# A change to a kernel

A Trainium2 kernel in raw Bass. Each change is traced through the code before it is run; then its result is given, and at the end why.

## The kernel

This version passes the check below. Parts that the changes do not touch are left out, as marked.

~~~python
from contextlib import ExitStack
import concourse.bass as bass
from concourse import mybir
F32 = mybir.dt.float32
F32R = mybir.dt.float32r
F16 = mybir.dt.float16
I32 = mybir.dt.int32
ALU = mybir.AluOpType
ACT = mybir.ActivationFunctionType
AX = mybir.AxisListType
P = 128
D = 512
B = 8
S = 512
# ... lines 15 to 17 left out
HD = 32
LAT = 128
E = 16
# ... lines 21 to 26 left out
NG = 4
NU = B * NG
# ... lines 29 to 37 left out
COLS = {"kv": (0, LAT), "q": (LAT, LAT), "r": (2 * LAT, 2 * HD)}
WEIGHTS = 4 * FI + 2 * D
# ... lines 40 to 42 left out
LATE = [(e_, n) for e_ in range(E) if GROUP[e_] > 3 for n in range(2)]
# ... lines 44 to 49 left out
        self.eng, self.seen = eng, {}
    def wait_ge(self, sem, value):
        if self.seen.get(sem.name, 0) < value:
            self.eng.wait_ge(sem, value)
            self.seen[sem.name] = value
# ... lines 55 to 60 left out
class Carve:
    def __init__(self, room):
        self.room, self.at = room, 0
    def __call__(self, shape, dtype=F32):
# ... lines 65 to 67 left out
        a = self.room[0:shape[0], self.at:self.at + size]
        self.at += size
# ... lines 70 to 95 left out
def norm_order(kind, b):
    return ([("stat", kind, b, i) for i in range(4)] + [("aggr", kind, b), ("root", kind, b)]
            + [("scale", kind, b, i) for i in range(4)] + [("residual", b, i) for i in range(4) if kind == "y"])
def half_order(u):
    return [("half", u, "k"), ("half", u, "q"), ("send", u)]
def normalise_order(u):
    return [("total", u), ("invert", u), ("divide", u), ("round", u), ("low", u)]
# ... lines 103 to 107 left out
FIRST_STEP = {
        "rest": (1, 1, 1, 2, 1, 2, 2, 3, 3, 5, 5, 5, 7, 7, 5, 8, 9, 9, 5, 7, 8, 10, 11, 9, 9, 9, 10, 10, 10, 10, 10, 10, 11, 12),
        "prepare": (26,),
        "early": (12, 13, 14, 14, 15, 15, 15, 16, 16, 17, 19, 19, 19, 19, 20, 20, 21, 21, 22, 22, 23, 23, 23, 25, 28, 30),
# ... lines 112 to 114 left out
STEP = {"split up": (5, 17, 17, 25, 26, 26, 36, 40), "split h": (43, 43, 44, 44), "last values0": 9, "total0": 8, "invert0": 9,
# ... lines 116 to 127 left out
START_STEP = {"turn": (3, 5, 7, 9), "tops": (0, 0, 0, 1, 2, 3, 5, 6, 7, 9, 10, 11, 13, 14, 15, 16), "rows": 31, "k": 0, "q": 1}
# ... lines 129 to 134 left out
def beside_order(u):
    b, g = u // NG, u % NG
    at = []
    def put(name, items):
        where = START_STEP[name] if u == 0 and name in START_STEP else STEP[f"{name}{g}"]
        at.extend(((32 * u + n, 1), x) for n, x in zip(where if isinstance(where, tuple) else [where] * len(items), items))
    if g == 0 and b:
        at.append(((32 * u, -1), ("again", b - 1)))
    if u == NU - 5:
        at.append(((32 * u, -1), ("early su",)))
    if u == NU - 2:
        at.append(((32 * u, -1), ("early hT",)))
        at.extend(((32 * u + n, 1), ("split up", i)) for i, n in enumerate(STEP["split up"]))
        at.extend(((32 * u + n, 1), ("split h", 0, k)) for k, n in enumerate(STEP["split h"]))
    for step in range(16):
        at.append(((32 * u + 2 * step, 0), ("scores", u) + divmod(step, 4)))
    if u + 1 < NU:
        due = START_STEP["tops"] if u == 0 else STEP[f"tops{g}"]
        for n in range(16):
            at.append(((32 * u + 2 * next(step for step in range(16) if due[step] > n), 2), ("top", u + 1) + divmod(n, 4)))
        put("rows", [("rows", u + 1)])
    put("values", [("values", u, i) for i in range(3)])
    if g >= 3 and b + 1 < B:
        put("qr", [("qr", b + 1, 0)])
    if g == 0 and b:
        put("qr", [("qr", b, 1)])
    if u:
        put("last values", [("values", u - 1, 3), ("keep", u - 1)])
        for x in ("total", "invert", "divide"):
            put(x, [(x, u - 1)])
        wait = 3 if u == NU - 3 else 9 if u == NU - 1 else 0
# ... lines 166 to 174 stand in the diff
        if b + 1 < B:
            put("turn", [("turn", b + 1, k) for k in range(4)])
        if b:
            put("project", [("project", b - 1, i) for i in range(4)])
    elif g == 1:
        if b + 1 < B:
            put("proj", [("proj", b + 1, w) for w in ("kv", "q")])
        if b:
            put("y", norm_order("y", b - 1))
    elif g == 2:
        if b + 1 < B:
            put("r", [("proj", b + 1, "r")])
        if b + 2 < B:
            put("r", [("load", b + 2)])
        if b:
            put("h", norm_order("h", b - 1))
    else:
        if b + 1 < B:
            put("v", [("v", b + 1, i) for i in range(4)])
        if b + 2 < B:
            put("n", norm_order("n", b + 2))
        if b:
            put("turn2", [("turn2", b - 1, k) for k in range(4)])
            put("route", [("route", b - 1)])
            put("fold", [("fold", b - 1)])
    return at
# ... lines 201 to 211 stand in the diff
def shared_order(b, step, take):
    out = []
    for i in range(8):
        out.append(("up", b, i))
        if b == 0 and i >= 2:
            out.append(("split down", i - 2))
        if b == FIRST and i < 4:
            out.append(("round up", 4 + i))
        if b == FIRST and 1 <= i <= 4:
            out += [("round down", 2 * i - 2), ("round down", 2 * i - 1)]
        out += step(i)
    if b == 0:
        out += [("split down", i) for i in (6, 7)]
    if b + 1 < B and b + 1 != FIRST:
        out += [("split h", b + 1, k) for k in range(4)]
    for i in range(4):
        out.append(("down", b, i))
        out += step(8 + i)
        out += take(b, i)
    return out
def first_order():
    at = []
    for name, items in (("rest", sum(after_order(B - 1), [])), ("prepare", [("prepare",)]),
                        ("early", [("choose early", 2)] * 26), ("late", [("choose late", 2)] * 34), ("weights", [("weights", 1)]),
                        ("invert", [("invert rows", n) for n in range(NCHUNK)] + [("index",)]),
                        ("spread", [("spread", n) for n in range(NCHUNK)]),
                        ("fetch", [("weights", 2)] + [("fetch", i) for i in range(4)] + [("move", i) for i in range(3)]
                         + [("fetch", i) for i in range(4, 7)] + [("weights", 3)])):
        at += zip(FIRST_STEP[name], items)
    beside = [x for _, x in sorted(at, key=lambda y: y[0])]
    due = sorted(n for n, _ in at)
    steps = [0]
    def step(n):
        steps[0] += 1
        more = []
        while due and due[0] < steps[0]:
            due.pop(0)
            more.append(beside.pop(0))
        return more
    out = [("load sd",)] + normalise_order(NU - 1)
# ... lines 252 to 254 left out
OVER = {LAST - 5: [("reload up", 0), ("reload up", 1)], LAST - 3: [("reload up", 2), ("reload up", 3), ("reload down",)],
        LAST - 1: [("split h", FIRST, k) for k in range(3)], LAST: [("split h", FIRST, 3)] + [("round up", i) for i in range(1, 4)]}
LATE_AT = {i: n for n, i in enumerate((0, 1, 2, 3, 5, 6, 7, 9, 10, 11))}
def experts_order():
    out = []
    for i in range(NTILE + 3):
        if i < NTILE:
            out.append(("e turn", i))
            if i == LAST:
                out.append(("reload h",))
            if i + 7 < NTILE:
                out.append(("fetch", i + 7))
            if i + 3 < NTILE:
                out.append(("move", i + 3))
        if 0 <= i - 2 < NTILE:
            out.append(("e rest", i - 2))
        if 0 <= i - 1 < NTILE:
            out.append(("e up", i - 1))
        if i in LATE_AT:
            out.append(("late weights", LATE_AT[i]))
        if 0 <= i - 2 < NTILE:
            out.append(("e turn2", i - 2))
        if i == LAST + 1:
            out.append(("round up", 0))
        if 0 <= i - 3 < NTILE:
            out.append(("e down", i - 3))
        if 0 <= i - 1 < NTILE:
            out.append(("e cast", i - 1))
# ... lines 283 to 290 left out
def combine_order():
    out = [("gather", n) for n in range(R)] + [("next h",)]
    added, scaled, side = [], [], []
    def settle():
        more = []
        for t in scaled:
            more.append(("finish", t))
            if PLACE[t] + R < NT:
                more.append(("gather", PLACE[t] + R))
# ... lines 300 to 303 left out
    def step(n):
        more = settle()
        if side and n < 8 and (n % 2 and n + 2 * len(side) > 7 or n == 6 and len(side) > 1):
            t = side.pop(0)
            more.append(("add", t))
            added.append(t)
        return more
    def take(b, i):
        t = 4 * b + i
        added.append(t)
# ... lines 314 to 321 left out
FILLS = ("turn", "proj", "half", "v", "total", "project", "turn2", "route", "fold", "bias")
class Sems:
    def __init__(self, make):
# ... lines 325 to 333 left out
        self.set, self.small, self.rope = make("pool_set"), make("dve_step"), make("rope_done")
        self.var = {k: make(f"var_{k}") for k in KINDS}
        self.off = {k: make(f"off_{k}") for k in KINDS}
        self.root = make("root_step")
        self.dT = make("dT_done")
        self.apart, self.apart_lo, self.plant_hi = (make(n) for n in ("apart_full", "apart_low", "plant_high"))
        self.scaled = {k: make(f"scaled_{k}") for k in KINDS}
        self.x1, self.hi = make("x1_done"), make("kq_high")
        self.top, self.max, self.rows = make("top_full"), make("max_done"), make("max_rows_step")
# ... lines 343 to 363 left out
def attention_room(K, tile):
    K.xt = tile([P, 4, D])
    K.wdl = tile([P, 4, WD], F32R)
    K.wdh = tile([P, 4, WD], F32R)
    K.ch = tile([P, 2, S], F32R)
    K.cl = tile([P, 2, S], F32R)
    K.wul = tile([P, 3, D], F32R)
    K.wuh = tile([P, 3, D], F32R)
    K.KR = tile([P, 2, 4, S], F32R)
    K.pe = tile([2 * HD, S])
    K.pt = tile([P, NP, S])
    stacks = tile([P, RS, 2, 4, S], F32R)
    K.Kc, K.Qc = ([stacks[:, (z + 1) % RS, n] for z in range(RS)] for n in range(2))
    K.kq = tile([P, 4, S], F32R)
    K.krx = tile([P, 2, S], F32R)
    K.QR = tile([P, 2, S], F32R)
    K.v = tile([P, VS, 4, P])
    K.xnT = tile([P, 4, S], F32R)
    K.cxl = tile([P, NG, S], F32R)
    K.wol = tile([P, 4, D], F32R)
    K.acc = tile([P, 4, S])
    K.rden = tile([P, S])
    K.krq = K.rden[0:2 * HD, :]
    K.woh = tile([P, 4, D], F32R)
    K.cxh = tile([P, NG, S], F32R)
    K.bo = tile([P, D])
    K.rwT = tile([P, 4, HD])
    K.fold = tile([P, E])
    K.bdkv = tile([P, 1])
    K.bdq = tile([P, 1])
    K.br = tile([2 * HD, 1])
    K.buk = tile([P, NG])
    K.buq = tile([P, NG])
    K.buv = tile([P, NG])
    K.ones = tile([P, HD])
    K.mhalf = tile([P, 4])
    K.dr = tile([P, S // HD])
    K.stats = {"n": tile([P, 4, 6])}
    K.mv = {"n": tile([P, 4, 2])}
    K.nw = {"n": tile([P, 5, 4])}
    both = tile([P, 2, 4, 6]), tile([P, 2, 4, 2]), tile([P, 2, 5, 4])
    for n, kind in enumerate("yh"):
        K.stats[kind], K.mv[kind], K.nw[kind] = (t[:, n] for t in both)
    K.mx = tile([P, 4, HD])
    K.mt = tile([P, 4, HD])
    K.yb = tile([P, 4, D])
    K.xb = tile([P, 4, D])
    K.kqs = [K.yb.bitcast(F32R) if u == 1 else K.kq for u in range(NU)]
    K.parts = K.xb[:, 0, :]
    K.w0, K.w0h, K.w0l = K.yb[:, 3, 0:2 * P], K.cxh[:, 0, 0:2 * P], K.cxh[:, 1, 0:2 * P]
    K.b0 = tile([P, 2])
    K.picks = K.acc[0:4, :, :]
def shared_room(K, tile):
    K.xnl = tile([P, 4, D], F32R)
    K.wd = tile([P, 4, WD])
    tile([P, 4 * WD + 4 * S])
    K.wu = tile([P, 3, D])
    tile([P, 3 * D + (8 + NP + 1 + 8 * RS + 4 + 2 + 2 + VS) * S])
    K.hs = tile([P, 4, S])
    K.cx = tile([P, NG, S])
    K.wo = tile([P, 4, D])
def ffn_room(K, tile):
    K.su = tile([P, 4, SI])
    K.fhT = tile([P, 2, 4, S])
    K.far = tile([P, 2, S])
    K.fso = tile([P, 2, D])
    K.sd = tile([P, 8, D])
    K.faT = tile([P, 8, S])
    K.w = tile([P, E, WEIGHTS])
    K.te = tile([1, NTILE + 1], I32)
    K.sl1 = tile([P, NT], I32)
    K.sl2 = tile([P, NT], I32)
    K.g1 = tile([P, NT])
    K.g2 = tile([P, NT])
    K.tok = tile([P, NT])
    K.row = tile([P, P])
    K.count = tile([P, NTILE])
    K.slots = [(tile([P, NT]), tile([P, NT])) for _ in range(2)]
    K.idx = tile([P, NTILE], I32)
    K.edh = tile([P, 2, 2, D], F32R)
    K.edl = [tile([P, 2, D], F32R)]
    K.eaTl = tile([P, 2, FI], F32R)
def split_room(K, tile):
    K.sul = tile([P, 4, SI], F32R)
    K.raw = tile([P, 4, S])
    K.hTh = tile([P, 4, S], F32R)
    K.hTl = tile([P, 4, S], F32R)
    K.sdl = tile([P, 8, D], F32R)
    K.aTh = tile([P, 8, S], F32R)
    K.suh = tile([P, 4, SI], F32R)
    K.sdh = tile([P, 8, D], F32R)
    K.aTl = tile([P, 8, S], F32R)
    K.ar = tile([P, 2, S])
    K.sq = tile([P, 2, S])
    K.ya, K.yc, K.x1, K.sh = (tile([P, R, D]) for _ in range(4))
    K.cstats = tile([P, R, 6])
    K.cmv = tile([P, R, 1, 2])
    K.crw = tile([P, R, 5, 1])
def second_room(K, tile):
    tile([P, 9 * 4 * S])
    K.su2 = tile([P, 4, SI])
    K.sd2 = tile([P, 8, D])
def part_room(K, tile):
    tile([P, 29 * S])
    K.edl.append(tile([P, 2, D], F32R))
    tile([P, 2 * S])
    K.eaTh = tile([P, 2, FI], F32R)
# ... lines 471 to 473 left out
    K.hot = tile([P, HOT, CHUNK, P], F16)
    K.tile = tile([P, HOT, CHUNK, NTILE], F16)
def choose_room(K):
    tile = Carve(K.w[:, PLACES[4]:, :].rearrange("p e n -> p (e n)"))
    K.sc, K.s, K.msk, K.eq, K.oh1, K.oh2, K.A, K.cum, K.cu2, K.tmp = (tile([P, NT, E]) for _ in range(10))
    K.tot = tile([P, NT, E])
    K.gs, K.gm = tile([P, NT, 4]), tile([P, NT, 4])
    K.p4 = [tile([P, NT * 4, 2]) for _ in range(2)]
    K.q4 = [tile([P, NT * 4]) for _ in range(3)]
    K.cmx, K.den = tile([P, NT]), tile([P, NT])
    K.whole = tile([P, NT]).bitcast(I32)
    K.nte = tile([P, 2, E])
    K.cst = tile([P, E])
    K.low, K.upp = tile([P, 4, 4]), tile([P, 4, 4])
    K.k128 = tile([P, NT])
    K.tid = tile([P, NTILE + 1])
    K.big = tile([P, E * NT])
    K.tbig = tile([1, NTILE + 1, E])
    K.eb = tile([P, E])
    K.tri, K.onesf = tile([P, P]), tile([P, P])
    K.tef, K.tec = tile([1, NTILE + 1]), tile([1, NTILE + 1])
    K.ntv = tile([P, E])
# ... lines 496 to 499 left out
    K.ht = room[0]
    K.hx = K.fhT[:, 0]
    K.eyo = [K.faT[:, k, :] for k in HOME]
    K.hTt = K.fso
    K.eav = K.far[:, :, FI:]
    K.ear = K.far[:, :, 0:FI]
    K.flat = K.w.rearrange("p e n -> p (e n)")
def part(w, i, a, b):
    return w, i, a, b
def load_expert(e, K, ins, e_, half):
    if half == 0:
# ... lines 511 to 514 left out
def tensor_program(e, K, Z):
# ... lines 516 to 539 left out
    def proj(b, what):
        at, n = COLS[what]
# ... lines 542 to 544 left out
        for k in range(4):
# ... lines 546 to 550 left out
            weight = [t[:, k, at:at + n] for t in (K.wdh, K.wdl)]
# ... lines 552 to 555 left out
    def v(b, i):
        bank = begin("v", b, i)
        drained("proj", b, "kv")
        w.wait_ge(Z.set, 6)
        latent = [[t[:, 0, i * P:(i + 1) * P]] for t in (K.ch, K.cl)]
        thrice(e, bank[:], latent, [[t[:, 2, :]] for t in (K.wuh, K.wul)]).then_inc(*end("v", b, i))
    def half(u, what):
        b, g = u // NG, u % NG
        n = 0 if what == "k" else 1
        bank = begin("half", u, what)
        drained("proj", b, "q" if n else "kv")
        w.wait_ge(Z.set, 6)
        weight = [[t[:, n, g * P:(g + 1) * P]] for t in (K.wuh, K.wul)]
        thrice(e, bank[:], weight, [[t[:, n, :]] for t in (K.ch, K.cl)]).then_inc(*end("half", u, what))
    def plant(what):
        n = 0 if what == "k" else 1
        drained("proj", 0, "q" if n else "kv")
        w.wait_ge(Z.w_lo, 2)
        weight = [[t[:, n * P:(n + 1) * P]] for t in (K.w0h, K.w0l)]
        thrice(e, SC[n][:], weight, [[t[:, n, :]] for t in (K.ch, K.cl)]).then_inc(Z.apart, 1)
    def bias():
        bank = begin("bias")
        w.wait_ge(Z.w2, 7 * 16)
        w.wait_ge(Z.w3, 4 * 16)
        for g in range(NG):
            t = e.matmul(bank[:], K.buv[:, g:g + 1].broadcast_to([P, P]), K.wo[:, g, :], start=g == 0, stop=g == 3)
        t.then_inc(*end("bias"))
    def top(u, j, i):
        z, n = u % RS, 16 * u + 4 * j + i
        if n >= 3:
            w.wait_ge(Z.max, n - 2)
        if u == 0:
# ... lines 588 to 594 stand in the diff
        b, z, n = u // NG, u % RS, 16 * u + 4 * i + j
        if n >= 2:
            w.wait_ge(Z.exp, n - 1)
        w.wait_ge(Z.stack[z], stacked(u))
        e.matmul(SC[n % 2][:], K.Kc[z][:, j, i * P:(i + 1) * P], K.Qc[z][:, j, :], start=True, stop=False)
        w.wait_ge(Z.rows, 2 * u + 2)
        if b:
            w.wait_ge(Z.KR[b % 2], repeated(b))
        else:
            w.wait_ge(Z.plant_hi, 11)
        w.wait_ge(Z.QR[u % 2], 2 * 16 * (b + 1))
        w.wait_ge(Z.set, 5)
        e.matmul(SC[n % 2][:], K.KR[0:68, b % 2, j, i * P:(i + 1) * P], K.QR[0:68, u % 2, :],
                 start=False, stop=True).then_inc(Z.score, 1)
    def values(u, i):
        b, g = u // NG, u % NG
        drained("v", b, i)
        if u:
            w.wait_ge(Z.kept, u)
        for j in range(4):
            n = 16 * u + 4 * i + j
            w.wait_ge(Z.exp, n + 1)
            t = e.matmul(CT[HD * j:HD * j + HD, :], K.v[:, u % VS, i, HD * j:HD * j + HD], K.pt[:, n % NP, :],
                         start=i == 0, stop=i == 3)
        t.then_inc(Z.pv, 1)
    def total(u):
        bank = begin("total", u)
        w.wait_ge(Z.set, 1)
        for j in range(4):
            w.wait_ge(Z.acc, 12 * u + 8 + j + 1)
# ... lines 625 to 651 left out
    def up(b, i):
# ... lines 653 to 657 left out
        if b == 0:
            w.wait_ge(Z.exp, 16 * NU)
# ... lines 660 to 668 left out
                w.wait_ge(Z.su2_hi, i + 1)
            else:
                w.wait_ge(Z.su_lo, i + 1)
            w.wait_ge(Z.h_lo if c else Z.h_hi, 4 * b + k + 1)
            t = e.matmul(bank[:], (K.sul if a else K.suh)[:, k, cut], (K.hTl if c else K.hTh)[:, k, :], start=m == 0, stop=m == 11)
        t.then_inc(Z.up, 1)
    def down(b, i):
        n = 4 * b + i
        bank = K.DN[n % 2]
        cut = slice(i * P, (i + 1) * P)
        if n >= 2:
            w.wait_ge(Z.so, n - 1)
        if n < 2:
            w.wait_ge(Z.max, 16 * NU)
        if b == FIRST:
            w.wait_ge(Z.yo, NTILE)
        pairs = [(a, c, k) for k in range(8) for a, c in ((0, 0), (0, 1), (1, 0))]
        for m, (a, c, k) in enumerate(pairs):
            w.wait_ge(Z.aT_lo if a else Z.aT_hi, 8 * b + k + 1)
            if c == 0 and b < FIRST:
                w.wait_ge(Z.sd_hi, k + 1)
            elif c == 0:
                w.wait_ge(Z.sd2_hi, k + 1)
            else:
                w.wait_ge(Z.sd_lo, k + 1)
            t = e.matmul(bank[:], (K.aTl if a else K.aTh)[:, k, cut], (K.sdl if c else K.sdh)[:, k, :], start=m == 0, stop=m == 23)
        t.then_inc(Z.dn, 1)
    def totals():
        w.wait_ge(Z.A, 1)
        w.wait_ge(Z.cc, 7 * 16)
        w.wait_ge(Z.kept, NU)
# ... lines 700 to 706 stand in the diff
        if late == n:
            totals()
        late += 1
    late = 0
    def spread(m):
        z = m % HOT
        w.wait_ge(Z.pair, 2 * (m + 1))
        if m == 0:
            drained("fold", B - 1)
            drained("route", B - 1)
        for n in range(CHUNK):
            t = e.matmul(K.T2[0][:, 0:NTILE], K.hot[:, z, n, :], K.tile[:, z, n, :],
                         start=m == 0 and n == 0, stop=m == NCHUNK - 1 and n == CHUNK - 1)
        t.then_inc(Z.inv, 1)
    reg = {}
    def e_up(i):
        z = i % 2
        w.wait_ge(Z.hTt, i + 1)
        w.wait_ge(Z.te, 1)
        for n in range(GROUP[min(i, E - 1)] + 1):
            w.wait_ge(Z.ew[n], 16 * 2 * GROUP.count(n))
        if i >= 2:
            w.wait_ge(Z.ear, i - 1)
        else:
            w.wait_ge(Z.sq, 8 * FIRST)
        reg[i] = e.value_load(K.te[0:1, i:i + 1], min_val=0, max_val=(E - 1) * WEIGHTS)
        for k in range(4):
            t = e.matmul(K.UP[z][:, 0:FI], K.hTt[:, z, k * P:(k + 1) * P], K.flat[:, bass.ds(reg[i] + k * FI, FI)],
                         start=k == 0, stop=k == 3)
        t.then_inc(Z.eu, 1)
    def e_turn2(i):
# ... lines 738 to 757 left out
    stages = {"turn": turn, "proj": proj, "v": v, "half": half, "plant": plant, "bias": bias, "top": top, "scores": scores,
              "values": values, "total": total, "project": project, "turn2": turn2, "route": route, "fold": fold, "up": up,
              "down": down, "choose late": lambda n: choose(0), "spread": spread, "e up": e_up, "e turn2": e_turn2,
              "e down": e_down}
    for name, *at in K.order:
        if name in stages:
            stages[name](*at)
def vector_program(e, K, Z):
# ... lines 766 to 790 left out
    def aggr(kind, b):
        if b:
            w.wait_ge(Z.off[kind], 2 * b)
# ... lines 794 to 796 left out
    def split_w(what):
# ... lines 798 to 805 left out
    def root(kind, b):
# ... lines 807 to 814 left out
        w.wait_ge(Z.root, 1)
# ... lines 816 to 823 left out
        e.tensor_tensor(nw[:, 3, :], mv[:, :, 0], r, ALU.mult).then_inc(Z.off[kind], 1)
        e.tensor_scalar(nw[:, 4, :], r, -1.0, None, ALU.mult).then_inc(Z.off[kind], 1)
    def turn(b, k):
        apart = b == 0 and k >= 2
        bank = K.SC[k - 2] if apart else begin("turn", b, k)
        if apart:
            w.wait_ge(Z.apart, k - 1)
        w.wait_ge(Z.xn_hi, 4 * b + k + 1)
        blocks = lambda t: t.rearrange("p (i s) -> p i s", s=P)
        t = e.tensor_tensor(K.xnl[:, :, k * P:(k + 1) * P], blocks(bank[:]), blocks(K.xnT[:, k, :]), ALU.subtract)
        if apart:
            t.then_inc(Z.apart_lo, 1)
        else:
            t.then_inc(*end("turn", b, k))
    def proj(b, what):
        if what != "r":
            n, bias_ = (0, K.bdkv) if what == "kv" else (1, K.bdq)
            bank = begin("proj", b, what)
            w.wait_ge(Z.c_hi, 2 * b + n + 1)
            e.scalar_tensor_tensor(out=K.cl[:, n, :], in0=bank[:], scalar=bias_[:], in1=K.ch[:, n, :], op0=ALU.add,
                                   op1=ALU.subtract).then_inc(*end("proj", b, what))
            return
        z = b % 2
        bank = begin("proj", b, "r")
        w.wait_ge(Z.w1b, 8 * 16)
        if b:
            w.wait_ge(Z.rope, 3 * b)
            w.wait_ge(Z.cx, NG * (b - 1) + 2)
        e.scalar_tensor_tensor(out=K.krq, in0=bank[0:2 * HD, :], scalar=K.br[:], in1=K.pe[:],
                               op0=ALU.add, op1=ALU.mult).then_inc(*end("proj", b, "r"))
        n = K.fill["proj", b, "r"]
        w.wait_ge(Z.free[n % 2], n // 2 + 1)
        if b >= 2:
# ... lines 857 to 863 stand in the diff
                w.wait_ge(Z.QR[y], 2 * 16 * (b - 1))
        e.tensor_copy(K.krx[0:64, z, :], K.krq).then_inc(Z.rope, 1)
        if b:
            rope_low(b)
    def rope_low(b=0):
        z = b % 2
        w.wait_ge(Z.rope, 3 * b + 1)
        e.tensor_tensor(K.krx[64:128, z, :], K.krq, K.krx[0:64, z, :], ALU.subtract).then_inc(Z.rope, 2)
    def half(u, what):
        g = u % NG
        n, bias_ = (0, K.buk) if what == "k" else (1, K.buq)
        bank = begin("half", u, what)
        w.wait_ge(Z.hi, 2 * u + (1 - n if queries_first(u) else n) + 1)
        e.scalar_tensor_tensor(out=K.kqs[u][:, 2 * n + 1, :], in0=bank[:], scalar=bias_[:, g:g + 1], in1=K.kqs[u][:, 2 * n, :],
                               op0=ALU.add, op1=ALU.subtract).then_inc(*end("half", u, what))
    def plant_low(what):
        n = 0 if what == "k" else 1
        w.wait_ge(Z.hi, n + 1)
        w.wait_ge(Z.apart, 2 + n + 1)
        e.scalar_tensor_tensor(out=K.kq[:, 2 * n + 1, :], in0=K.SC[n][:], scalar=K.b0[:, n:n + 1], in1=K.kq[:, 2 * n, :],
                               op0=ALU.add, op1=ALU.subtract).then_inc(Z.apart_lo, 1)
        w.wait_ge(Z.apart_lo, 2 + 5 * n + 1)
        for j in range(4):
            rows = slice(HD * j, HD * (j + 1))
            out = K.Qc[0][HD:2 * HD, j, :] if n else K.Kc[0][2 * HD:3 * HD, j, :]
            e.tensor_copy(out, K.kq[rows, 2 * n + 1, :]).then_inc(Z.apart_lo, 1)
            if n and j:
                e.tensor_copy(K.Qc[0][2 * HD:3 * HD, j, :], K.kq[rows, 2, :]).then_inc(Z.apart_lo, 1)
    def bias():
        bank = begin("bias")
        e.tensor_tensor(K.bo[:], K.bo[:], bank[:], ALU.add).then_inc(*end("bias"))
    def top(u, j, i):
        n = 16 * u + 4 * j + i
        w.wait_ge(Z.top, n + 1)
        w.wait_ge(Z.set, 3)
# ... lines 899 to 901 left out
    def rows(u):
# ... lines 903 to 910 left out
        for q in range(4):
            t = e.tensor_reduce(tiles[:, :, q, :], K.mt[HD * q:HD * q + 4, :, :].unsqueeze(3), AX.X, ALU.max, negate=True)
        t.then_inc(Z.rows, 1)
    def invert(u):
        bank = begin("total", u)
        if u:
            w.wait_ge(Z.cx, u)
            w.wait_ge(Z.rope, 3 * min(1 + max(u // NG, (u + 2) // NG), B) if u >= 2 else 3)
# ... lines 919 to 923 left out
        e.transpose(K.rden, K.dr.unsqueeze(2).broadcast_to([P, S // HD, HD])).then_inc(Z.rden, 1)
# ... lines 925 to 940 left out
    def begun():
        w.wait_ge(Z.score, 16 * NU)
        w.wait_ge(Z.pv, 4 * NU)
        w.wait_ge(Z.acc, 12 * NU)
        w.wait_ge(Z.exp, 16 * NU)
        for u in range(NU - RS, NU):
            w.wait_ge(Z.stack[u % RS], stacked(u))
    def split_h(b, k):
        if b == 0:
            w.wait_ge(Z.score, 16 * (NU - NG))
# ... lines 951 to 963 left out
    def split_down(k):
# ... lines 965 to 980 left out
    def choose():
# ... lines 982 to 987 left out
        e.tensor_tensor(s, sc, K.eb.unsqueeze(1).broadcast_to(shp), ALU.add).then_inc(*choice.next())
# ... lines 989 to 1011 left out
        gi = K.gs.unsqueeze(3).broadcast_to(s44)
        gj = K.gs.unsqueeze(2).broadcast_to(s44)
# ... lines 1014 to 1019 left out
        e.tensor_tensor(t4, t4, K.upp.unsqueeze(1).broadcast_to(s44), ALU.mult).then_inc(*choice.next())
        yield
        e.tensor_tensor(e4, e4, K.low.unsqueeze(1).broadcast_to(s44), ALU.mult).then_inc(*choice.next())
# ... lines 1023 to 1033 left out
        e.tensor_tensor(msk.rearrange("p t (g c) -> p t g c", c=4), s.rearrange("p t (g c) -> p t g c", c=4),
                        K.gm.unsqueeze(3).broadcast_to(s44), ALU.mult).then_inc(*choice.next())
        yield
        for oh, g in ((K.oh1, K.g1), (K.oh2, K.g2)):
# ... lines 1038 to 1041 left out
            e.tensor_tensor(eq, msk, mx.unsqueeze(2).broadcast_to(shp), ALU.is_equal).then_inc(*choice.next())
            yield
            chained()
            e.tensor_tensor(eq, eq, K.cst.unsqueeze(1).broadcast_to(shp), ALU.mult).then_inc(*choice.next())
# ... lines 1046 to 1050 left out
            e.tensor_tensor(oh, eq, mx.unsqueeze(2).broadcast_to(shp), ALU.is_equal).then_inc(*choice.next())
# ... lines 1052 to 1077 left out
    def place():
# ... lines 1079 to 1097 left out
        e.tensor_tensor(bv, a[:, NT - 1, :].unsqueeze(2).broadcast_to([P, E, NT]),
                        K.k128.unsqueeze(1).broadcast_to([P, E, NT]), ALU.is_gt).then_inc(*choice.next())
# ... lines 1100 to 1119 left out
        e.tensor_tensor(K.tbig, K.nte[0:1, x, :].unsqueeze(1).broadcast_to(s1),
                        K.tid[0:1, :].unsqueeze(2).broadcast_to(s1), ALU.is_le).then_inc(*choice.next())
# ... lines 1122 to 1148 left out
        e.tensor_tensor(a, a, K.nte[:, y, :].unsqueeze(1).broadcast_to(shp), ALU.add).then_inc(*choice.next())
# ... lines 1150 to 1195 left out
    run = {"early": choose(), "late": place()}
# ... lines 1197 to 1199 left out
    def spread(m):
        z, (n, c) = m % HOT, divmod(m, 2)
        q, r = (a[:, CHUNK * n:CHUNK * (n + 1)].unsqueeze(2) for a in K.slots[c])
        tokens = K.tok[:, CHUNK * n:CHUNK * (n + 1)].unsqueeze(2)
# ... lines 1204 to 1208 left out
        e.tensor_tensor(K.hot[:, z], K.row.unsqueeze(1).broadcast_to(rows), r.broadcast_to(rows), ALU.is_equal).then_inc(Z.pair, 1)
        e.tensor_tensor(K.tile[:, z], K.count.unsqueeze(1).broadcast_to(tiles), q.broadcast_to(tiles), ALU.is_equal).then_inc(*choice.next())
        chained()
        e.tensor_tensor(K.tile[:, z], K.tile[:, z], tokens.broadcast_to(tiles), ALU.mult).then_inc(Z.pair, 1)
# ... lines 1213 to 1235 left out
    def e_rest(i):
        w.wait_ge(Z.te, 1)
        at = e.value_load(K.te[0:1, i:i + 1], min_val=0, max_val=(E - 1) * WEIGHTS)
        w.wait_ge(Z.w_hi, ROUNDED + i + 1)
        given = K.flat[:, bass.ds(at + 4 * FI, 2 * D)].rearrange("p (k n) -> p k n", k=2)
# ... lines 1241 to 1297 left out
    def finish(t):
# ... lines 1299 to 1302 left out
        if t == NT - 1:
            w.wait_ge(Z.add, csteps.n)
            for half in range(2):
                cut = slice(half * D // 2, (half + 1) * D // 2)
# ... lines 1307 to 1311 left out
    stages = {"stat": stat, "aggr": aggr, "root": root, "rope low": rope_low,
              "split w": lambda what: what == "u" or split_w(what), "plant low": plant_low, "turn": turn, "low": low, "proj": proj, "half": half, "bias": bias, "top": top, "rows": rows, "invert": invert,
              "project": project, "fold": fold, "split h": split_h, "split up": split_up, "split down": split_down, "round down": round_down, "up": up,
              "choose early": lambda n: advance("early", n), "choose late": lambda n: advance("late", n), "invert rows": spread,
              "index": index, "e turn": e_turn, "e rest": e_rest, "e up": e_up, "e turn2": e_turn2, "weigh": weigh, "add": add, "rescale": rescale, "finish": finish}
    for name, *at in K.order:
        if name in stages:
            stages[name](*at)
def scalar_program(e, K, Z, ins):
# ... lines 1321 to 1331 left out
    def split_w(what):
# ... lines 1333 to 1342 left out
        e.copy(high, given).then_inc(Z.w_hi, 1)
    def scale(kind, b, i):
        x = K.xb if b == 1 else K.xt
        src, out = {"n": (x, x), "y": (K.yb, K.yb), "h": (K.xb, K.yb)}[kind]
        w.wait_ge(Z.off[kind], 2 * (b + 1))
# ... lines 1348 to 1351 left out
    def turn(b, k):
# ... lines 1353 to 1361 left out
        e.copy(K.xnT[:, k, :], bank[:]).then_inc(Z.xn_hi, 1)
    def proj(b, what):
# ... lines 1364 to 1368 left out
        if b:
            filled("half", NG * b - 1, "q")
            filled("v", b - 1, 3)
        e.activation(K.ch[:, n, :], bank[:], ACT.Identity, bias=bias_[:]).then_inc(Z.c_hi, 1)
    def v(b, i):
# ... lines 1374 to 1377 left out
        n = min(NG, VS - first)
        groups = bank[:].rearrange("p (g d) -> p g d", d=P)
        if n < NG:
            e.copy(K.v[:, 0:NG - n, i, :], groups[:, n:, :])
        e.copy(K.v[:, first:first + n, i, :], groups[:, 0:n, :]).then_inc(*end("v", b, i))
    def half(u, what):
        g = u % NG
        n, bias_ = (0, K.buk) if what == "k" else (1, K.buq)
        bank = begin("half", u, what)
        last = 0 if u == 2 else u - 1
        if u > 1:
            w.wait_ge(Z.stack[last % RS], stacked(last))
        if u == 2:
            w.wait_ge(Z.apart_lo, 15)
        e.activation(K.kqs[u][:, 2 * n, :], bank[:], ACT.Identity, bias=bias_[:, g:g + 1]).then_inc(Z.hi, 1)
    def plant(what):
        n = 0 if what == "k" else 1
        w.wait_ge(Z.apart, 2 + n + 1)
        w.wait_ge(Z.w1b, 8 * 16)
        e.activation(K.kq[:, 2 * n, :], K.SC[n][:], ACT.Identity, bias=K.b0[:, n:n + 1]).then_inc(Z.hi, 1)
        w.wait_ge(Z.hi, n + 1)
        for j in range(4 if n else 2):
            e.copy((K.Qc if n else K.Kc)[0][0:HD, j, :], K.kq[HD * j:HD * (j + 1), 2 * n, :]).then_inc(Z.plant_hi, 1)
            if n and j == 0:
                e.copy(K.Qc[0][2 * HD:3 * HD, 0, :], K.kq[0:HD, 2, :]).then_inc(Z.plant_hi, 1)
    def plant_rest():
        for j in range(2, 4):
            e.copy(K.Kc[0][0:HD, j, :], K.kq[HD * j:HD * (j + 1), 0, :]).then_inc(Z.plant_hi, 1)
    def repeat():
        rep = lambda r: K.krx[r:r + HD, 0, :].unsqueeze(1).broadcast_to([HD, 4, S])
# ... lines 1408 to 1415 stand in the diff
        if n >= NP:
            u0, s0 = divmod(n - NP, 16)
            i0, j0 = divmod(s0, 4)
            w.wait_ge(Z.pv, 4 * u0 + i0 + 1)
            w.wait_ge(Z.acc, 12 * u0 + 4 * (max(i0, 1) - 1) + j0 + 1)
        e.activation(K.pt[:, n % NP, :], K.SC[n % 2][:], ACT.Exp, scale=SCALE).then_inc(Z.exp, 1)
    def keep(u):
        b, g = u // NG, u % NG
        w.wait_ge(Z.pv, 4 * (u + 1))
        if b:
            filled("project", b - 1, 3)
        e.copy(K.cx[:, g, :], K.CT[:]).then_inc(Z.kept, 1)
    def round_(u):
        g = u % NG
        w.wait_ge(Z.cx, u + 1)
        e.copy(K.cxh[:, g, :], K.cx[:, g, :]).then_inc(Z.cx_hi, 1)
    def turn2(b, k):
        bank = begin("turn2", b, k)
        if b:
            filled("route", b - 1)
            w.wait_ge(Z.hTs, 16 * b)
        if b + 2 < B:
            filled("proj", b + 2, "r")
        e.copy(K.hs[:, k, :], bank[:]).then_inc(*end("turn2", b, k))
    def route(b):
        bank = begin("route", b)
        w.wait_ge(Z.x1s, 16 * (b + 1))
        w.wait_ge(Z.scaled["h"], 4 * (b + 1))
        e.copy(K.parts, bank[:]).then_inc(*end("route", b))
    def begun():
        w.wait_ge(Z.score, 16 * NU)
        w.wait_ge(Z.pv, 4 * NU)
        w.wait_ge(Z.acc, 12 * NU)
        w.wait_ge(Z.max, 16 * NU)
        for u in range(NU - RS, NU):
            w.wait_ge(Z.stack[u % RS], stacked(u))
    def split_h(b, k):
# ... lines 1453 to 1455 left out
        e.copy(K.hTh[:, k, :], K.raw[:, k, :]).then_inc(Z.h_hi, 1)
    def split_up(i):
        cut = slice(i * P, (i + 1) * P)
        w.wait_ge(Z.score, 16 * (NU - 2))
        w.wait_ge(Z.su, 16)
        e.copy(K.suh[:, :, cut], K.su[:, :, cut]).then_inc(Z.su_hi, 1)
    def round_up(i):
        cut = slice(i * P, (i + 1) * P)
        w.wait_ge(Z.su2[i // 2], 16)
        e.copy(K.suh[:, :, cut], K.su2[:, :, cut]).then_inc(Z.su2_hi, 1)
# ... lines 1466 to 1487 left out
    def store(b, i):
# ... lines 1489 to 1494 left out
        e.copy(K.sq[:, i % 2, :], K.DN[n % 2][:]).then_inc(Z.so, 1)
# ... lines 1496 to 1505 left out
    early = [0]
    def choose(n):
        if early[0] == 0:
            sig()
        early[0] += 1
# ... lines 1511 to 1516 left out
    def e_down(i):
# ... lines 1518 to 1524 left out
        e.copy(K.eyo[r], K.DN[z][:]).then_inc(Z.yo, 1)
    def e_cast(i):
        w.wait_ge(Z.te, 1)
        at = e.value_load(K.te[0:1, i:i + 1], min_val=0, max_val=(E - 1) * WEIGHTS)
# ... lines 1529 to 1534 left out
        given = K.flat[:, bass.ds(at + 4 * FI, 2 * D)].rearrange("p (k n) -> p k n", k=2)
        e.copy(K.edh[:, i % 2], given).then_inc(Z.w_hi, 1)
    def e_turn2(i):
# ... lines 1538 to 1541 left out
        e.copy(K.eaTh[:, z, :], K.T2[z][:, 0:FI]).then_inc(Z.eaT_hi, 1)
    def late_weights(n):
        e_, half = LATE[n]
        w.wait_ge(Z.dn, 4 * FIRST)
        load_expert(e, K, ins, e_, half).then_inc(Z.ew[GROUP[e_]], 16)
    def take(b, i):
# ... lines 1548 to 1552 left out
        e.copy(K.sh[:, n % R, :], K.DN[t % 2][:]).then_inc(Z.so, 1)
# ... lines 1554 to 1571 left out
    stages = {"split w": split_w, "round": round_, "scale": scale, "turn": turn, "proj": proj, "v": v, "half": half, "plant": plant, "plant rest": plant_rest, "repeat": repeat, "scores": scores, "keep": keep,
              "turn2": turn2, "route": route, "split h": split_h, "split up": split_up, "round up": round_up,
              "up": up, "store": store, "choose early": choose, "late weights": late_weights, "e up": e_up, "e cast": e_cast, "e turn2": e_turn2,
              "e down": e_down, "take": take, "rescale": rescale, "finish": finish}
    for name, *at in K.order:
        if name in stages:
            stages[name](*at)
def gpsimd_program(e, K, Z, ins):
    w = Waiter(e)
    col = lambda name: ins[name].rearrange("(p o) -> p o", o=1)
    e.dma_start(K.bdkv[:], col("L0_attn_b_DKV")).then_inc(Z.w1b, 16)
    e.dma_start(K.bdq[:], col("L0_attn_b_DQ")).then_inc(Z.w1b, 16)
    e.dma_start(K.br[0:HD, :], col("L0_attn_b_KR")).then_inc(Z.w1b, 16)
    e.dma_start(K.br[HD:, :], col("L0_attn_b_QR")).then_inc(Z.w1b, 16)
    e.dma_start(K.w0.rearrange("p (n c) -> p n c", c=P), ins["c_w0"]).then_inc(Z.w1b, 16)
    e.dma_start(K.b0[:], ins["c_b0"]).then_inc(Z.w1b, 16)
    e.dma_start(K.pe[0:HD, :], ins["c_pe"]).then_inc(Z.w1b, 16)
    e.dma_start(K.pe[HD:, :], ins["c_pe"]).then_inc(Z.w1b, 16)
    e.memset(K.ones[:], 1.0).then_inc(Z.set, 1)
    e.memset(K.mhalf, -0.5).then_inc(Z.set, 1)
    e.memset(K.mx, 0.0).then_inc(Z.set, 1)
    chain = Steps(Z.root)
    def split_w(what):
        if what == "d":
            w.wait_ge(Z.w2, 7 * 16)
            w.wait_ge(Z.root, chain.n)
            for z in range(2):
                if z:
                    w.wait_ge(Z.set, 3 + z)
                e.tensor_copy(K.KR[64:68, z, :, :], K.picks).then_inc(Z.set, 1)
        elif what == "u":
# ... lines 1603 to 1608 stand in the diff
        n = 16 * u + 4 * i + j
        w.wait_ge(Z.exp, n + 1)
        if i > 1:
            w.wait_ge(Z.acc, 12 * u + 4 * (i - 2) + j + 1)
        elif u:
            m = K.fill["total", u - 1]
            w.wait_ge(Z.full[m % 2], m // 2 + 1)
        else:
            w.wait_ge(Z.set, 5)
        a = K.pt[:, (n - 4) % NP, :] if i == 1 else K.acc[:, j, :]
        e.tensor_tensor(K.acc[:, j, :], a, K.pt[:, n % NP, :], ALU.add).then_inc(Z.acc, 1)
    def divide(u):
        g = u % NG
        w.wait_ge(Z.kept, u + 1)
        w.wait_ge(Z.rden, u + 1)
        ctx = K.cx[:, g, :]
        e.tensor_tensor(ctx, ctx, K.rden, ALU.mult).then_inc(Z.cx, 1)
    def root(kind, b):
        mv, nw = K.mv[kind], K.nw[kind]
        ve, t, r = nw[:, 0, :], nw[:, 1, :], nw[:, 2, :]
        if (kind, b) == ("n", 0):
            w.wait_ge(Z.small, START_ROOT)
            w.wait_ge(Z.set, 2)
            e.tensor_tensor(r, ve, K.mhalf, ALU.pow).then_inc(*chain.next())
            return
        w.wait_ge(Z.var[kind], 4 * (b + 1))
        if b:
            w.wait_ge(Z.scaled[kind], 4 * b)
        e.tensor_scalar(ve, mv[:, :, 1], EPS, None, ALU.add).then_inc(*chain.next())
        w.wait_ge(Z.root, chain.n)
        w.wait_ge(Z.set, 2)
        e.tensor_tensor(r, ve, K.mhalf, ALU.pow).then_inc(*chain.next())
        w.wait_ge(Z.root, chain.n)
        e.tensor_tensor(t, r, r, ALU.mult).then_inc(*chain.next())
        w.wait_ge(Z.root, chain.n)
        e.tensor_tensor(t, t, ve, ALU.mult).then_inc(*chain.next())
        w.wait_ge(Z.root, chain.n)
        e.tensor_scalar(t, t, 0.5, -1.5, ALU.mult, ALU.add).then_inc(*chain.next())
        w.wait_ge(Z.root, chain.n)
        e.tensor_tensor(r, r, t, ALU.mult).then_inc(*chain.next())
        w.wait_ge(Z.root, chain.n)
        e.tensor_tensor(nw[:, 3, :], mv[:, :, 0], r, ALU.mult).then_inc(Z.off[kind], 1)
        e.tensor_scalar(nw[:, 4, :], r, -1.0, None, ALU.mult).then_inc(Z.off[kind], 1)
    def residual(b, i):
# ... lines 1653 to 1655 left out
    def split_down(k):
        w.wait_ge(Z.sd, 16)
        w.wait_ge(Z.score, 16 * NU)
        w.wait_ge(Z.pv, 4 * NU)
        for u in range(NU - RS, NU):
            w.wait_ge(Z.stack[u % RS], stacked(u))
        w.wait_ge(Z.exp, 16 * NU)
        w.wait_ge(Z.max, 16 * NU)
        e.tensor_copy(K.sdh[:, k, :], K.sd[:, k, :]).then_inc(Z.sd_hi, 1)
    early = [0]
    def choose(n):
        if early[0] == 0:
            m = K.fill["fold", B - 1]
            w.wait_ge(Z.free[m % 2], m // 2 + 1)
            w.wait_ge(Z.x1s, 16 * B)
            w.wait_ge(Z.h2s, 16 * B)
            w.wait_ge(Z.hTs, 16 * B)
            e.memset(K.onesf, 1.0).then_inc(Z.set, 1)
        early[0] += 1
    def fetch(i):
        if i < 4:
            w.wait_ge(Z.idx, 1)
            w.wait_ge(Z.up, 8 * FIRST)
        else:
            w.wait_ge(Z.hx[i % 4], 16 * 4 * (i // 4))
        e.indirect_dma_start(K.ht[:, i % 4, :], None, K.h_d, bass.IndirectOffsetOnAxis(K.idx[:, i:i + 1], 0)).then_inc(Z.ht[i % 4], 16)
    def weights(n):
        if n < 2:
            return
        w.wait_ge(Z.inv, NCHUNK)
        if n == 3:
            w.wait_ge(Z.up, 8 * FIRST)
        for e_ in range(E):
            if GROUP[e_] == n:
                for half in range(2):
                    load_expert(e, K, ins, e_, half).then_inc(Z.ew[n], 16)
    def gather(n):
        t, z = TILES[n], n % R
        w.wait_ge(Z.ed, NTILE)
        for i in range(LAST - OUT + 1, LAST + 1):
            w.wait_ge(Z.yps[i % OUT], 16 * (i // OUT + 1))
        if n >= R:
# ... lines 1698 to 1704 stand in the diff
            stages[name](*at)
def sync_program(e, K, Z, ins):
    w = Waiter(e)
    w4 = lambda n: ins[n].rearrange("(k p) n -> p k n", p=P)
    x_d = ins["L0_attn_x"].rearrange("b (t p) d -> b p t d", p=P)
    x1v = K.x1_d.rearrange("(b t p) d -> b p t d", p=P, t=4)
    hv = K.h_d.rearrange("(b t p) d -> b p t d", p=P, t=4)
    def filled(*label):
        n = K.fill[label]
        w.wait_ge(Z.full[n % 2], n // 2 + 1)
    def drained(*label):
        n = K.fill[label]
        w.wait_ge(Z.free[n % 2], n // 2 + 1)
    for i in range(4):
        e.dma_start(K.xt[:, i, :], x_d[0, :, i, :]).then_inc(Z.x0[i], 16)
    e.dma_start(K.ident[:], ins["c_ident"]).then_inc(Z.ident, 16)
    for name, (at, n) in (("L0_attn_W_DKV", COLS["kv"]), ("L0_attn_W_DQ", COLS["q"]), ("L0_attn_W_KR", (2 * LAT, HD)),
                          ("L0_attn_W_QR", (2 * LAT + HD, HD))):
        e.dma_start(K.wd[:, :, at:at + n], w4(name)).then_inc(Z.w1, 16)
    e.dma_start(K.picks, ins["c_sel"]).then_inc(Z.w2, 16)
    for n, name in enumerate(("L0_attn_W_UK", "L0_attn_W_UQ", "L0_attn_W_UV")):
        e.dma_start(K.wu[:, n, :], ins[name]).then_inc(Z.w2, 16)
    e.dma_start(K.buk[:], ins["L0_attn_b_UK"]).then_inc(Z.w2, 16)
    e.dma_start(K.buq[:], ins["L0_attn_b_UQ"]).then_inc(Z.w2, 16)
    e.dma_start(K.buv[:], ins["L0_attn_b_UV"]).then_inc(Z.w2, 16)
    e.dma_start(K.xb[:], x_d[1]).then_inc(Z.x, 16)
    e.dma_start(K.bo[:], ins["L0_attn_b_O"].partition_broadcast(P)).then_inc(Z.w3, 16)
    e.dma_start(K.wo, w4("L0_attn_W_O")).then_inc(Z.w3, 16)
    e.dma_start(K.rwT[:], w4("c_rwT")).then_inc(Z.w3, 16)
    e.dma_start(K.fold[:], ins["c_fold"]).then_inc(Z.w3, 16)
    def load(b):
        filled("proj", b - 1, "r")
        e.dma_start(K.xt[:], x_d[b]).then_inc(Z.x, 16)
    def proj(b, what):
# ... lines 1739 to 1741 left out
        rep = lambda r, k: raw(K.krx[r:r + HD, z, :].unsqueeze(1).broadcast_to([HD, k, S]))
        w.wait_ge(Z.rope, 3 * (b + 1))
        if b >= 2:
            w.wait_ge(Z.score, 16 * NG * (b - 1))
        e.dma_start(raw(K.KR[0:HD, z, :, :]), rep(0, 4)).then_inc(Z.KR[z], 16)
        e.dma_start(raw(K.KR[HD:2 * HD, z, :, :]), rep(64, 4)).then_inc(Z.KR[z], 16)
    def qr(b, y):
        w.wait_ge(Z.rope, 3 * (b + 1))
        if b:
            w.wait_ge(Z.score, 16 * (NG * b - 1 + y))
        e.dma_start(raw(K.QR[0:HD, y, :]), raw(K.krx[96:128, b % 2, :])).then_inc(Z.QR[y], 16)
        e.dma_start(raw(K.QR[HD:2 * HD, y, :]), raw(K.krx[32:64, b % 2, :])).then_inc(Z.QR[y], 16)
    def plant(what):
# ... lines 1755 to 1757 left out
        for j in range(4):
            e.dma_start(raw(K.Kc[0][HD:2 * HD, j, :]), raw(K.kq[HD * j:HD * (j + 1), 0, :])).then_inc(Z.stack[0], 16)
    def plant_low(what):
        if what == "q":
            return
        rep = lambda r: raw(K.krx[r:r + HD, 0, :].unsqueeze(1).broadcast_to([HD, 4, S]))
        w.wait_ge(Z.rope, 1)
        e.dma_start(raw(K.Kc[0][96:128, :, :]), rep(0)).then_inc(Z.stack[0], 16)
        e.dma_start(raw(K.Qc[0][96:128, :, :]), rep(32)).then_inc(Z.stack[0], 16)
    def send(u):
# ... lines 1768 to 1771 left out
        parts = [("k", K.Kc, ((0, 0), (1, 0), (2, 1))), ("q", K.Qc, ((0, 2), (1, 3), (2, 2)))]
        for what, stack, bands in parts[::-1] if queries_first(u) else parts:
            drained("half", u, what)
# ... lines 1775 to 1778 left out
        rep = lambda r: raw(K.krx[r:r + HD, y, :].unsqueeze(1).broadcast_to([HD, 4, S]))
        w.wait_ge(Z.rope, 3 * (b + 1))
        e.dma_start(raw(K.Kc[z][96:128, :, :]), rep(0)).then_inc(Z.stack[z], 16)
        e.dma_start(raw(K.Qc[z][96:128, :, :]), rep(32)).then_inc(Z.stack[z], 16)
# ... lines 1783 to 1790 left out
    def residual(b, i):
# ... lines 1792 to 1806 left out
    def early_hT():
        filled("v", B - 1, 3)
        filled("half", NU - 1, "q")
        w.wait_ge(Z.hTs, 16)
        e.dma_start(K.raw, K.hT_d[0]).then_inc(Z.hT, 16)
    def load_sd():
        w.wait_ge(Z.score, 16 * NU)
# ... lines 1814 to 1827 left out
    def weights(n):
# ... lines 1829 to 1834 left out
        for e_ in range(E):
            if GROUP[e_] == n:
                for half in range(2):
                    load_expert(e, K, ins, e_, half).then_inc(Z.ew[n], 16)
# ... lines 1839 to 1853 left out
    early = [0]
    def choose(n):
        if early[0] == 0:
# ... lines 1857 to 1864 left out
        early[0] += 1
# ... lines 1866 to 1894 left out
    stages = {"load": load, "proj": proj, "qr": qr, "plant": plant, "plant low": plant_low, "send": send, "again": again, "residual": residual, "scale": scale, "turn2": turn2, "early su": early_su,
              "early hT": early_hT, "load sd": load_sd, "split h": split_h, "weights": weights, "prepare": prepare, "move": move, "e down": e_down,
              "choose early": choose, "reload up": reload_up, "reload h": reload_h,
              "reload down": reload_down, "next h": lambda: next_h(FIRST), "gather": gather, "finish": finish}
    for name, *at in K.order:
        if name in stages:
            stages[name](*at)
# ... lines 1902 to 1905 left out
    K = Box()
    K.x1_d, K.h_d, sh_d = (dram(n, [T, D]) for n in ("x1_scratch", "h_scratch", "sh_scratch"))
    K.yp_d = dram("yp_scratch", [NROW, D])
    K.hT_d = dram("hT_scratch", [B, P, 4, S])
    K.shv = sh_d.rearrange("(t p) d -> t p d", p=P)
    K.ypv = K.yp_d.rearrange("(t p) d -> t p d", p=P)
    K.outv = out.rearrange("b s d -> (b s) d").rearrange("(t p) d -> t p d", p=P)
    K.order = attention_order() + first_order() + experts_order() + combine_order()
    apart = [("turn", 0, 2), ("turn", 0, 3)]
    K.fill = {x: n for n, x in enumerate(x for x in K.order if x[0] in FILLS and x not in apart)}
    with ExitStack() as ctx:
        sb = lambda n, s: ctx.enter_context(nc.sbuf_tensor(n, s, F32))
        K.ident = sb("ident", [P, P])
        K.lg = sb("lg", [P, NT, E])
        banks = [ctx.enter_context(nc.psum_tensor(f"bank{i}", [P, S], F32)) for i in range(8)]
        K.SC, K.MX, K.MS, K.CT = banks[0:2], banks[2:5], banks[5:7], banks[7]
        K.UP, K.DN, K.TR, K.T2 = banks[0:2], banks[2:4], (banks[4], banks[7]), banks[5:7]
# ... lines 1923 to 1927 left out
        Z = Sems(lambda name: ctx.enter_context(nc.semaphore(name)))
# ... lines 1929 to 1948 left out
def _constants():
# ... lines 1950 to 1956 left out
    one = np.ones((4, 4), np.float32)
    return {
# ... lines 1959 to 1965 left out
        "c_tok": (np.arange(T, dtype=np.float32) - T // 2).reshape(NT, P).T.copy(),
        "c_row": np.arange(P, dtype=np.float32).reshape(4, HD).T.reshape(P).copy(),
        "c_sel": np.ascontiguousarray(np.broadcast_to(np.eye(4, dtype=np.float32)[:, :, None], (4, 4, S))),
# ... lines 1969 to 1971 left out
def kernel(**inputs):
# ... lines 1973 to 1987 left out
    for n, a in given.items():
# ... lines 1989 to 1994 left out
~~~

## The check

Each version is built for the chip and then run in the instruction-level simulator with its race detector on. The run must end, and the outputs must be finite and agree with the reference within bounds. A version can fail by a data race, a semaphore race, a deadlock, NaN or inf, wrong values, a read of memory that it has not written, or a refusal by the build. The simulator fills memory that was never written with NaN and refuses most reads of bytes that still belong to an earlier tile. The race detector takes semaphore waits and drains, with what follows from them, as order. Queue order serves between TensorE's matmuls and transposes, except in the row-tile case below; on another engine it does not order a compute instruction's write after an earlier compute instruction's read, whatever the distance. It also counts as data races, when nothing orders them, two engines on one PSUM bank and 32-partition quadrant, reads included; two matmuls from different row tiles of one tiling mode into one bank and quadrant; and two Pool instructions in which different Q7 cores both read or both write the same 16 partitions, the cores being counted from each operand's start partition. A wait on an engine's compute instruction covers its earlier compute instructions. Most reads of SBUF or PSUM bytes last written under another tensor's name are refused, padding included.

## Change 1, to the kernel above

~~~diff
--- before.py
+++ after.py
@@ -166,9 +166,11 @@
         for x in ("round", "low"):
             at.append(((32 * u + STEP[f"{x}{g}"] + wait, 1), (x, u - 1)))
     if u + 2 < NU:
-        put("k", [("half", u + 2, "k")])
-        put("q", [("half", u + 2, "q")])
-        at.append(((32 * u + max(STEP[f"k{g}"], STEP[f"q{g}"]), 1), ("send", u + 2)))
+        places = {x: START_STEP[x] if u == 0 else STEP[f"{x}{g}"] for x in "kq"}
+        if u == NU - 3:
+            places = {"k": 2, "q": 4}
+        at.extend(((32 * u + n, 1), ("half", u + 2, x)) for x, n in places.items())
+        at.append(((32 * u + max(places.values()), 1), ("send", u + 2)))
     if u == 1:
         at.extend(((32 * u + n, 1), x) for n, x in ((17, ("bias",)), (18, ("split w", "o"))))
     if g == 0:
@@ -201,11 +203,11 @@
 def attention_order():
     n0, n1, (turns, projs, vs) = norm_order("n", 0), norm_order("n", 1), before_order(0)
     tops = [("top", 0, j, i) for j in range(4) for i in range(4)]
-    out = n0[:6] + [("split w", "d")] + n0[6:] + turns + [("split w", "0")] + n1[:2] + projs[:1] + [("split w", "u")] + n1[2:6]
+    out = n0[:6] + [("split w", "d")] + n0[6:] + turns + [("split w", "0")] + n1[:2] + [("split w", "u")] + projs[:1] + n1[2:6]
     out += [projs[2], ("plant", "k"), ("plant low", "k"), projs[1], ("rope low",), ("plant rest",), ("plant", "q"), ("plant low", "q")]
-    out += half_order(1) + n1[6:] + [("qr", 0, 0), ("qr", 0, 1)] + tops[:4]
+    out += [("qr", 0, 0), ("qr", 0, 1)] + half_order(1) + n1[6:] + tops[:4]
     for i in range(4):
-        out += [vs[i]] + [("repeat",)] * (i == 1) + tops[4 + 2 * i:6 + 2 * i]
+        out += [vs[i]] + [("repeat",)] * (i == 0) + tops[4 + 2 * i:6 + 2 * i]
     out += tops[12:] + [("rows", 0)]
     out += [x for _, x in sorted(sum((beside_order(u) for u in range(NU)), []), key=lambda y: y[0])]
     return out + [("values", NU - 1, 3), ("keep", NU - 1), ("again", B - 1)]
@@ -588,7 +590,7 @@
             w.wait_ge(Z.plant_hi, 6 + j)
             w.wait_ge(Z.apart_lo, 9 + 2 * j)
         if u == 1:
-            w.wait_ge(Z.plant_hi, 13)
+            w.wait_ge(Z.set, 8)
         w.wait_ge(Z.stack[z], stacked(u))
         e.matmul(MX[n % 3][:], K.Qc[z][:, j, i * P:(i + 1) * P], K.Kc[z][:, j, :], start=True, stop=True).then_inc(Z.top, 1)
     def scores(u, i, j):
@@ -700,7 +702,7 @@
         w.wait_ge(Z.max, 16 * NU)
         flat = K.A.rearrange("p t e -> p (t e)")
         e.matmul(K.TR[0][:], K.tri, flat, start=True, stop=True).then_inc(Z.totals, 1)
-        w.wait_ge(Z.set, 7)
+        w.wait_ge(Z.set, 9)
         e.matmul(K.TR[1][:], K.onesf, flat, start=True, stop=True).then_inc(Z.totals, 1)
     def choose(n):
         nonlocal late
@@ -857,7 +859,8 @@
             u = NG * (b - 2) + 3
             w.wait_ge(Z.stack[u % RS], stacked(u))
             if b == 2:
-                w.wait_ge(Z.plant_hi, 13)
+                w.wait_ge(Z.plant_hi, 11)
+                w.wait_ge(Z.set, 8)
             else:
                 w.wait_ge(Z.KR[z], repeated(b - 2))
             for y in range(2):
@@ -1408,8 +1411,6 @@
         w.wait_ge(Z.rope, 3)
         e.copy(K.KR[0:HD, 0, :, :], rep(0)).then_inc(Z.plant_hi, 1)
         e.copy(K.KR[HD:2 * HD, 0, :, :], rep(64)).then_inc(Z.plant_hi, 1)
-        e.copy(K.Kc[1][96:128, :, :], rep(0)).then_inc(Z.plant_hi, 1)
-        e.copy(K.Qc[1][96:128, :, :], rep(32)).then_inc(Z.plant_hi, 1)
     def scores(u, i, j):
         n = 16 * u + 4 * i + j
         w.wait_ge(Z.score, n + 1)
@@ -1603,6 +1604,15 @@
             w.wait_ge(Z.set, 5)
             w.wait_ge(Z.w_hi, 2)
             e.tensor_tensor(K.wul, K.wu, K.wuh, ALU.subtract).then_inc(Z.set, 1)
+    def repeat():
+        rep = lambda r: K.krx[r:r + HD, 0, :].unsqueeze(1).broadcast_to([HD, 4, S])
+        w.wait_ge(Z.rope, 1)
+        w.wait_ge(Z.top, 1)
+        w.wait_ge(Z.off["n"], 4)
+        w.wait_ge(Z.set, 6)
+        e.tensor_copy(K.Kc[1][96:128, :, :], rep(0)).then_inc(Z.set, 1)
+        w.wait_ge(Z.set, 7)
+        e.tensor_copy(K.Qc[1][96:128, :, :], rep(32)).then_inc(Z.set, 1)
     def scores(u, i, j):
         if i == 0:
             return
@@ -1698,7 +1708,7 @@
             w.wait_ge(Z.cs[z], 16 * (n // R))
         e.indirect_dma_start(K.ya[:, z, :], None, K.yp_d, bass.IndirectOffsetOnAxis(K.sl1[:, t:t + 1], 0)).then_inc(Z.cg[z], 16)
         e.indirect_dma_start(K.yc[:, z, :], None, K.yp_d, bass.IndirectOffsetOnAxis(K.sl2[:, t:t + 1], 0)).then_inc(Z.cg[z], 16)
-    stages = {"split w": split_w, "scores": scores, "divide": divide, "root": root, "residual": residual, "split down": split_down, "choose early": choose,
+    stages = {"split w": split_w, "repeat": repeat, "scores": scores, "divide": divide, "root": root, "residual": residual, "split down": split_down, "choose early": choose,
               "fetch": fetch, "weights": weights, "gather": gather}
     for name, *at in K.order:
         if name in stages:
~~~

### Trace

1. The hunks in order.
- `beside_order`: the places of `("half", u+2, "k"/"q")` and `("send", u+2)` come from a dict; for u = NU-3 = 29 they become 2 and 4. Touches `K.fill` numbering, banks `K.MS`, `K.kq`, `Z.hi`, `Z.stack`.
- `attention_order`: `("split w","u")` moves ahead of `projs[:1]`; `qr` moves ahead of `half_order(1)`; `repeat` moves from after `vs[1]` to after `vs[0]`.
- TensorE `top`, u = 1: `Z.plant_hi` 13 becomes `Z.set` 8.
- `totals`: `Z.set` 7 becomes 9.
- VectorE `proj`, b = 2: `Z.plant_hi` 13 becomes `Z.plant_hi` 11 plus `Z.set` 8.
- ScalarE `repeat` loses the copies into `K.Kc[1][96:128]` and `K.Qc[1][96:128]`.
- GpSimd gains `repeat` with those two copies, each incrementing `Z.set`, and the stage entry.

2. Count of `Z.set`, all from GpSimd: memsets of `ones`, `mhalf`, `mx` give 1, 2, 3; `split w d` gives 4, 5; `K.wul` gives 6; the new copies give 7, 8; `memset(K.onesf)` gives 9. So `top(1)` at 8 has both copies and `totals` at 9 has `onesf`. The increments 6, 7, 8 are chained by `w.wait_ge(Z.set, 6)` and `w.wait_ge(Z.set, 7)`, so waits at 5, 6 and 8 keep one meaning. `onesf` comes after `Z.free` of `("fold", B-1)`, many `Z.acc` waits later on the same engine. No semaphore race arises here.

3. Count of `Z.plant_hi`: `plant k` 2 copies (1, 2), `plant_rest` 2 (3, 4), `plant q` 4 + 1 (5 to 9), ScalarE `repeat` 2 (10, 11). The old 12 and 13 are gone. The two printed waits on 13 are both rewritten; `scores` waits on 11, which is still reached. VectorE `proj(2,"r")` overwrites `K.krx[0:64, 0, :]`; among its readers are ScalarE's KR copies (11) and the Pool copies (`Z.set` 8), and both waits precede the write.

4. Removed block: the two ScalarE copies sat under `w.wait_ge(Z.rope, 3)`, which stays for the KR copies. The Pool copies read `rep(0)` = `krx[0:32, 0]` and `rep(32)` = `krx[32:64, 0]`, both written by `e.tensor_copy(K.krx[0:64, z, :], K.krq).then_inc(Z.rope, 1)`. `rope_low` writes only 64:128. `w.wait_ge(Z.rope, 1)` therefore covers the read.

5. Is the destination free? `K.Kc[1]` is `stacks[:, (1+1) % RS, 0]`, `K.Qc[1]` the same slot with n = 1. `send(1)` writes bands 0, 1, 2, partitions 0 to 95; its 96:128 DMAs follow lines 1775 to 1778, which are left out, and the old ScalarE copies into the same rows show that u = 1 gets these rows from `repeat`. In `shared_room` the padding `3 * D + (8 + NP + 1 + 8 * RS + ...) * S` spans the stacks, so `wd`, `wu`, `wo` do not overlay them. The first reader is `top(1, j, i)`, behind `Z.set` 8. The next writer of the slot is `send(1 + RS)`, whose waits at 1768 to 1771 are left out; any wait on `top(1)` or `scores(1)` inherits `Z.set` 8 through TensorE.

6. Legality on GpSimd. Both operands are SBUF, so the PSUM ban does not apply. Input shape [32, 4, 512] with step 0 in the middle dim, output [32, 4, 512]; partitions come from dim 0 alone, later dims stay in the row. Starts are 0 or 32 for input, 96 for output, all quadrant starts. Both sides are F32R; GpSimd already writes F32R in `tensor_copy(K.KR[64:68, ...], K.picks)`, which also shifts the start partition from 0 to 64. Reading F32R happens in `tensor_tensor(K.wul, K.wu, K.wuh, ...)`. Nothing printed makes the operands illegal; the Trainium skill does not say more on a broadcast input here.

7. The Q7 rule. Cores count from each operand's start, so the new copies have cores 0, 1 reading partitions 0:32 or 32:64 and writing 96:128. The Trainium skill's GPSIMD Engine Reference states that consecutive Pool instructions are no barrier between cores, so each neighbour needs a wait.
- Earlier: `root("n",0)` and `root("n",1)` on 128 partitions, where cores 2, 3 read 32:64 and cores 6, 7 write 96:128. The last two instructions of `root("n",1)` increment `Z.off["n"]`; b = 0 gives 2 on VectorE, b = 1 brings 4. `w.wait_ge(Z.off["n"], 4)` covers them and everything before. `wul` is covered by `Z.set` 6.
- `split w 0` and `split w o` fall through the printed Pool branches "d" and "u".
- Between the copies: both write 96:128 with the same cores, and `Z.set` 7 chains them.

8. Later neighbour. The next Pool instruction is `scores(0, 1, 0)`, n = 4, on 128 partitions: cores 2, 3 read 32:64 and cores 6, 7 write 96:128, unlike the copies. Is it ordered after `Z.set` 8? It waits `Z.exp` 5 and `Z.set` 5; the latter is already seen. `Z.exp` 5 needs `Z.score` 5 from TensorE. In `beside_order(0)`, `due` = (0,0,0,1,2,...): for n = 0 the first step with `due[step] > 0` is 3, key (6, 2). `scores` step 4, that is (0,1,0), has key (8, 0). So TensorE executes `w.wait_ge(Z.set, 8)` in `top(1,0,0)` before it issues score 5. The chain set 8, score 5, exp 5, Pool add orders the pair. All later Pool work follows the same wait.

9. Deadlock? Pool `repeat` needs `Z.rope` 1, `Z.top` 1 (`tops[:4]`), `Z.off["n"]` 4 and `Z.set` 6, all from items earlier in `K.order`. `wul` now stands before `projs[0]`; it waits `Z.set` 5 and `Z.w_hi` 2, both from `split w` stages at or before that place. On ScalarE, `repeat` after `v(0,0)` waits `Z.rope` 3, given earlier by `rope low`. On the sync queue `qr(0, y)` waits `Z.rope` 3 and now precedes `send(1)`; `Z.QR` counts are unchanged and only DMA issue order shifts. Every wait points backwards.

10. First hunk, u = 0: halves at `START_STEP` k = 0, q = 1 as before. `send(2)` moves from the `STEP` maximum to key (1, 1), appended after half q, so the stable sort keeps it behind. It drains both halves; its slot waits are left out. `half(3)` on ScalarE still waits `stacked(2)`. For u = 1 to 28 nothing changes.

11. First hunk, u = 29 (b = 7, g = 1): halves of unit 31 at keys 930 and 932, k before q. `Z.hi` uses `queries_first(u)`, which is left out; if the function put the queries first for unit 31, the count would mismatch. The printed lines give no evidence of that. ScalarE waits `stacked(30)`, sent in unit 28. The latents for b = 7 were projected in unit 25. `send(31)` at 932 needs the slot's previous unit finished, which lies earlier. `early hT` at unit 30 still follows `("half", 31, "q")`. Bank parity is recomputed from `K.fill`.

12. Weighing. The semaphore counts agree, the moved reads and writes are each waited on, and no cycle shows. The riskiest new access is the Pool copy into `K.Qc[1][96:128]` beside the following 128-partition Pool add, closed by `w.wait_ge(Z.set, 8)` in `top(1,0,0)` ahead of score 5. Residual risk lies in the unseen `queries_first` and `send` waits. The version is expected to pass.

Verdict before the run: it passes the check (chance of passing: 77 in 100).

### Result

The version passed the check.

## Why change 1 passed

A near version failed with a data race:

~~~text
RaceCondition: Serialization hazard (Pool instruction with Q7 core 6 writing SBUF partitions 96-111 then Pool instruction with Q7 core 0 writing SBUF partitions 96-111): the earlier instruction is Pool instruction #28 and engine Pool is only synchronized with Pool instructions through #26 when the current instruction issues; two Q7 cores both reading, or both writing, the same 16 SBUF partitions at the same time can corrupt data and hang the Pool engine (seen on trn2 hardware). Make the Pool engine wait for the earlier instruction's completion before it issues the current one.
Earlier instruction:
[cut]
~~~

From that version to this one (the hunks that bear on the fault; one other is left out):

~~~diff
--- before.py
+++ after.py
@@ -1607,4 +1609,5 @@
         w.wait_ge(Z.rope, 1)
         w.wait_ge(Z.top, 1)
+        w.wait_ge(Z.off["n"], 4)
         w.wait_ge(Z.set, 6)
         e.tensor_copy(K.Kc[1][96:128, :, :], rep(0)).then_inc(Z.set, 1)
~~~

The place most likely to break was the first new Pool copy, `e.tensor_copy(K.Kc[1][96:128, :, :], rep(0))`. Q7 cores are counted from each operand's start partition, so core 0 writes partitions 96-111 here. A 128-partition Pool instruction writes them with core 6. The message states the rule: two cores both writing, or both reading, the same 16 partitions need a completion wait between the instructions. The Trainium skill's GPSIMD Engine Reference says that consecutive Pool instructions are no barrier between cores.

The near version lacked `w.wait_ge(Z.off["n"], 4)`. Its message shows core 6 and then core 0 on 96-111, with instruction #28 earlier and Pool synchronized only through #26. The message cuts the earlier instruction, but in the printed order the last two Pool instructions before `repeat` are the last two of `root("n", 1)`, the writes of `nw[:, 3, :]` and `nw[:, 4, :]`; this fits the two uncovered ones, #27 and #28. They increment `Z.off["n"]`, not `Z.root`, so no chain wait follows them. `Z.set` 6 belongs to `K.wul`, which comes earlier, and `Z.rope` 1 and `Z.top` 1 did not reach them. The value 4 is 2 from batch 0 plus these 2.

Before the change these copies ran on ScalarE, where no Q7 rule applies. On the later side, `w.wait_ge(Z.set, 8)` in `top(1, 0, 0)` precedes score 5 and so the first Pool add. No chip run was made.

The trace in hindsight. Step 7 decided it: it named cores 6, 7 of `root("n",1)` against cores 0, 1 of the copies and closed the pair with `Z.off["n"]` 4, the line the near version lacked. Step 8 closed the later side, key (6, 2) before (8, 0). Steps 5, 10 and 11 rested on left-out lines of `send` and `queries_first`; step 7's value 2 for batch 0 rested on the partly printed VectorE `root`. The pass settles, for the simulator, those doubts and the legality of the broadcast input in step 6.

To carry over. When a copy whose operands start at a partition other than 0 moves onto GpSimd, count the Q7 cores from each operand's start and find a completion wait against the Pool instruction just before and just after it. Check especially trailing instructions that increment a semaphore other than the engine's chain.
